# A change to a kernel

A Trainium2 kernel in Tile for eight cores. Each change is traced through the code before it is run; then its result is given, and at the end why.

## The inputs

From the reference program:

~~~python
kernel_name = 'mk_perceiver_d1_seqx_r4_670a15'
~~~

The reference program's inputs, by name, type and shape, before any split over the cores:

~~~text
x: bfloat16 [4, 256, 256]
ctx_1024: bfloat16 [4, 4096, 256]
L0_xattn_w1_w: bfloat16 [256, 256]
L0_xattn_w1_b: bfloat16 [256]
L0_xattn_w2_w: bfloat16 [256, 512]
L0_xattn_w2_b: bfloat16 [256]
L0_attn_q_w: bfloat16 [256, 256]
L0_attn_q_b: bfloat16 [256]
L0_attn_k_w: bfloat16 [256, 256]
L0_attn_k_b: bfloat16 [256]
L0_attn_v_w: bfloat16 [256, 256]
L0_attn_v_b: bfloat16 [256]
L0_attn_o_w: bfloat16 [256, 256]
L0_attn_o_b: bfloat16 [256]
L0_ffn_gate_w: bfloat16 [8, 256]
L0_ffn_wg: bfloat16 [8, 1024, 256]
L0_ffn_wu: bfloat16 [8, 1024, 256]
L0_ffn_wd: bfloat16 [8, 256, 1024]
~~~

## The kernel

This version passes the check below. Parts that the changes do not touch are left out, as marked.

~~~python
import ml_dtypes
import numpy as np
from concourse import bass, mybir
from concourse.replica_groups import get_hbm_peer
BF = mybir.dt.bfloat16
F32 = mybir.dt.float32
I32 = mybir.dt.int32
ACTF = mybir.ActivationFunctionType
OP = mybir.AluOpType
AX = mybir.AxisListType
GROUPS = [list(range(8))]
NEG = -1.0e30
CAP = 64
def input_shard_spec():
    pair = ("core_a", "core_b")
    return {
        "x": (pair, None, None),
        "ctx_1024": (pair, "hbm", None),
    }
def kernel(tc, ins, outs):
    nc = tc.nc
    PE = nc.tensor
    V = nc.vector
    A = nc.scalar
    G = nc.gpsimd
# ... lines 26 to 32 stand in the diff
    ok = (k[None, :] >= q[:, None]) & (k[None, :] <= q[:, None] + 64)
    first = ok & ((blk[:, None] == 1) | (k[None, :] >= 64))
    mask_np = np.where(np.stack([first, ok]), 0.0, NEG).astype(ml_dtypes.bfloat16)
    const_d = nc.inline_tensor(const_np, name="const_tab")
    mask_d = nc.inline_tensor(mask_np, name="mask_tab")
    with (
        tc.tile_pool(name="sb", bufs=1) as sb,
        tc.tile_pool(name="wk", bufs=2) as wk,
        tc.tile_pool(name="pS", bufs=2, space=bass.MemoryType.PSUM) as pS,
        tc.tile_pool(name="pT", bufs=4, space=bass.MemoryType.PSUM) as pT,
    ):
        def T(shape, dt, name):
            return sb.tile(shape, dt, name=name)
        def ps2(name="s"):
            return pS.tile([128, 1024], F32, name=name, tag="s")
        def ps(name="m"):
            return pT.tile([128, 512], F32, name=name, tag="t")
        def pt(name="t"):
            return pT.tile([128, 512], F32, name=name, tag="t")[:].bitcast(BF)
# ... lines 52 to 58 stand in the diff
        A.dma_start(out=cst[:, 0:128], in_=const_d[:, 0:128])
        xin = ins["x"][0]
        nc.sync.dma_start(out=x_bf[:, 0, :], in_=xin[bass.ds(half * 128, 128), :])
        nc.sync.dma_start(out=x_bf[:, 1, :], in_=xin[bass.ds(128 - half * 128, 128), :])
        A.dma_start(out=w1n[:], in_=ins["L0_xattn_w1_w"].rearrange("(n p) d -> p n d", p=128))
        csrc = ins["ctx_1024"][0].rearrange("(n p) d -> p n d", p=128)
        for i in range(4):
            (A if i == 0 else nc.sync).dma_start(out=ctx[:, 4 * i : 4 * i + 4, :], in_=csrc[:, 4 * i : 4 * i + 4, :])
        b1r = T([2, 128], BF, "b1r")
        G.dma_start(out=b1r[:], in_=ins["L0_xattn_w1_b"].rearrange("(n p) -> n p", p=128))
        w2n = T([128, 2, 512], BF, "w2n")
        G.dma_start(out=w2n[:], in_=ins["L0_xattn_w2_w"].rearrange("(n p) d -> p n d", p=128))
        wn = {}
# ... lines 72 to 78 stand in the diff
        wun = T([128, 8, 256], BF, "wun")
        wdn = T([128, 2, 1024], BF, "wdn")
        wsrc = {nm: ins[f"L0_ffn_{nm}"] for nm in ("wg", "wu", "wd")}
        def expert_view(nm, e):
# ... lines 83 to 100 stand in the diff
        tri = cst[:, 128:256]
        iota = cst[:, 256:384]
        ones = T([128, 128], BF, "ones")
        V.memset(ones[:], 1.0)
        one = ones[0:1, :]
        epsb = T([128, 1], F32, "epsb")
        V.memset(epsb[:], 1e-5)
        def tr(dst, src):
            PE.transpose(dst, src, ident[0 : src.shape[0], 0 : src.shape[0]])
        def rstd(src, nm):
            st = wk.tile([128, 6], F32, name="st" + nm)
            mv = wk.tile([128, 2], F32, name="mv" + nm)
            rs = wk.tile([128, 1], F32, name="rs" + nm)
            V.bn_stats(out=st[:], in_=src)
            V.bn_aggr(out=mv[:], in_=st[:])
            A.activation(rs[:], mv[:, 1:2], ACTF.Ln, bias=epsb[:, 0:1])
            A.activation(rs[:], rs[:], ACTF.Exp, scale=-0.5)
            return mv, rs
        def layernorm(src, dst, nm):
            mv, rs = rstd(src, nm)
            V.tensor_scalar(dst, src, mv[:, 0:1], rs[:, 0:1], OP.subtract, OP.mult)
        def wtrans(src, nm, ncol):
            p = pt(nm)
            for dc in range(ncol // 128):
                for oc in range(2):
                    tr(p[:, dc * 256 + oc * 128 : dc * 256 + oc * 128 + 128], src[:, oc, dc * 128 : dc * 128 + 128])
            return p
        h1 = T([128, 2, 256], BF, "h1")
        w1T = T([128, 2, 256], BF, "w1T")
# ... lines 130 to 137 left out
        cv = T([128, 2, 2], F32, "cv")
# ... lines 139 to 141 left out
        zA = T([128, 130], F32, "zA")
        zB = T([128, 128], F32, "zB")
        rA = T([128, 130], F32, "rA")
        rB = T([128, 128], F32, "rB")
        zs = {1: zA[:].bitcast(BF)[:, 0:256], 0: zB[:].bitcast(BF)}
        zr = {0: rA[:].bitcast(BF)[:, 0:256], 1: rB[:].bitcast(BF)}
        w2T = T([128, 4, 256], BF, "w2T")
        base = T([128, 2, 256], BF, "base")
        units = [(1, 0), (1, 1), (0, 0), (0, 1)]
        cps, sps, pr, ptp, prT, ozp, oTt, z0 = {}, {}, {}, {}, {}, {}, {}, {}
        def ctx_mm(i):
            cps[i] = pt("cp")
            for dc in range(2):
                for j in range(4):
                    tr(cps[i][:, dc * 512 + j * 128 : dc * 512 + j * 128 + 128], ctx[:, 4 * i + j, dc * 128 : dc * 128 + 128])
        def ctx_cp(i, dc, op):
            op(ctxT[:, dc, 512 * i : 512 * i + 512], cps[i][:, 512 * dc : 512 * dc + 512])
        def s_mm(u):
            t, kh = units[u]
            sps[u] = ps2()
            for c in range(2):
                for dc in range(2):
                    k0 = 1024 * kh + 512 * c
                    PE.matmul(sps[u][:, 512 * c : 512 * c + 512], lhsT=bfT[:, dc, t * 128 : t * 128 + 128], rhs=ctxT[:, dc, k0 : k0 + 512], start=dc == 0, stop=dc == 1)
        def s_max(u):
            t, kh = units[u]
            V.tensor_reduce(negm[:, t, kh : kh + 1], sps[u][:], AX.X, OP.max, negate=True)
        def s_exp(u, c):
            t, kh = units[u]
            if c == 0:
                pr[u] = wk.tile([128, 8, 128], BF, name="pr")
            A.activation(
                pr[u][:, 4 * c : 4 * c + 4, :].rearrange("p a b -> p (a b)"), sps[u][:, 512 * c : 512 * c + 512], ACTF.Exp,
                bias=negm[:, t, kh : kh + 1], accum_out=ssum[:, t, kh, c : c + 1],
            )
        def stats(t):
            V.tensor_tensor(negM[:, t : t + 1], negm[:, t, 0:1], negm[:, t, 1:2], OP.min)
            A.activation(av[:, t, :], negm[:, t, :], ACTF.Exp, bias=negM[:, t : t + 1], scale=-1.0)
            V.tensor_mul(ssum[:, t], av[:, t, :].unsqueeze(2).to_broadcast([128, 2, 2]), ssum[:, t])
            V.tensor_reduce(stot[:, t : t + 1], ssum[:, t].rearrange("p a b -> p (a b)"), AX.X, OP.add)
            V.reciprocal(rtot[:, t : t + 1], stot[:, t : t + 1])
            V.tensor_scalar_mul(cv[:, t, :], av[:, t, :], rtot[:, t : t + 1])
            A.activation(lse[:, 1 - t : 2 - t], stot[:, t : t + 1], ACTF.Ln)
            V.tensor_sub(zA[:, 129 - t : 130 - t], lse[:, 1 - t : 2 - t], negM[:, t : t + 1])
        def pt_mm(u, c):
            if c == 0:
                ptp[u] = pt("pp")
                prT[u] = wk.tile([128, 8, 128], BF, name="prT")
            for j in range(4 * c, 4 * c + 4):
                tr(ptp[u][:, j * 128 : j * 128 + 128], pr[u][:, j, :])
        def pt_cp(u, c, op):
            op(prT[u][:, 4 * c : 4 * c + 4, :].rearrange("p a b -> p (a b)"), ptp[u][:, 512 * c : 512 * c + 512])
        def o_mm(u):
            t, kh = units[u]
            ozp[u] = ps("oz")
            for dc in range(2):
                for j in range(8):
                    PE.matmul(ozp[u][:, dc * 128 : dc * 128 + 128], lhsT=ctx[:, 8 * kh + j, dc * 128 : dc * 128 + 128], rhs=prT[u][:, j, :], start=j == 0, stop=j == 7)
            oTt[u] = wk.tile([128, 2, 128], BF, name="oT")
        def o_cp(u):
            A.copy(oTt[u][:].rearrange("p a b -> p (a b)"), ozp[u][:, 0:256])
        def z_mm(u):
            for dc in range(2):
                PE.matmul(ozp[u][:, 256:512], lhsT=oTt[u][:, dc, :], rhs=w2T[:, 2 + dc, :], start=dc == 0, stop=dc == 1)
        def z_out(u):
            t, kh = units[u]
            if kh == 0:
                z0[t] = wk.tile([128, 256], F32, name="z0")
                A.mul(z0[t][:], ozp[u][:, 256:512], cv[:, t, 0:1])
            else:
                V.scalar_tensor_tensor(zs[t], ozp[u][:, 256:512], cv[:, t, 1:2], z0[t][:], OP.mult, OP.add)
        def send(dst, src, stream):
            with tc.collective(replica_groups=GROUPS, shared_outs=[dst[:]], sems=1, stream=stream) as cc:
                (recv,) = cc.sems
                for arm in tc.SwitchCoreId(engines=[mybir.EngineType.Pool], n=128):
                    peer = get_hbm_peer(arm.pa)
                    cc.remote_dma(
                        dst[:], src[:], remote_sem=recv, pid=peer.peer_pid,
                        routing_id=peer.peer_routing_id, dma_engine_mask=peer.peer_dma_mask,
                    )
                cc.wait_inc(recv, 16, acquire=[dst[:]])
        def make_base(t):
            p = ps("bs")
            PE.matmul(p[:, 0:256], lhsT=one, rhs=b2r[:], start=True, stop=False)
# ... lines 226 to 231 stand in the diff
            p = wtrans(w1n, "w1p", 256)
            AC(w1T[:].rearrange("p a b -> p (a b)"), p[:, 0:512])
            ctx_mm(0)
            ln = {t: rstd(x_bf[:, t, :], f"a{t}") for t in (1, 0)}
            ctx_cp(0, 0, AC)
            for t in (1, 0):
                V.tensor_scalar(h1[:, t, :], x_bf[:, t, :], ln[t][0][:, 0:1], ln[t][1][:, 0:1], OP.subtract, OP.mult)
            ctx_cp(0, 1, AC)
            ctx_mm(1)
            hp = pt()
            for t in (1, 0):
                for dc in range(2):
                    tr(hp[:, dc * 256 + t * 128 : dc * 256 + t * 128 + 128], h1[:, t, dc * 128 : dc * 128 + 128])
            bp = ps()
            for t in (1, 0):
                tt = slice(t * 128, t * 128 + 128)
                DV(h1T[:, :, tt], hp[:, 0:512].rearrange("p (a b) -> p a b", a=2)[:, :, tt])
                for kc in range(2):
                    for dc in range(2):
                        PE.matmul(bp[:, kc * 256 + t * 128 : kc * 256 + t * 128 + 128], lhsT=w1T[:, dc, kc * 128 : kc * 128 + 128], rhs=h1T[:, dc, tt], start=dc == 0, stop=dc == 1)
                if t == 1:
                    p = pt()
                    tr(p[:, 0:2], b1r[:])
                    DV(b1c[:], p[:, 0:2])
                for kc in range(2):
                    V.tensor_scalar(bfT[:, kc, tt], bp[:, kc * 256 + t * 128 : kc * 256 + t * 128 + 128], b1c[:, kc : kc + 1], 1.0 / 16.0, OP.add, OP.mult)
                if t == 1:
                    ctx_cp(1, 0, AC)
                    ctx_cp(1, 1, AC)
# ... lines 261 to 272 left out
            p = wtrans(w2n, "w2p", 512)
            AC(w2T[:].rearrange("p a b -> p (a b)"), p[:])
            pt_mm(0, 0)
            pt_mm(0, 1)
            pt_cp(0, 0, DV)
            pt_cp(0, 1, DV)
            s_exp(1, 0)
            s_mm(2)
            s_exp(1, 1)
            s_max(2)
            o_mm(0)
            o_cp(0)
            pt_mm(1, 0)
            pt_mm(1, 1)
            pt_cp(1, 0, DV)
            pt_cp(1, 1, DV)
            s_mm(3)
            stats(1)
            s_exp(2, 0)
            s_exp(2, 1)
            z_mm(0)
            z_out(0)
            s_max(3)
            o_mm(1)
            o_cp(1)
            pt_mm(2, 0)
            pt_mm(2, 1)
            pt_cp(2, 0, DV)
            pt_cp(2, 1, DV)
            z_mm(1)
            s_exp(3, 0)
# ... lines 304 to 309 stand in the diff
            pt_mm(3, 1)
            pt_cp(3, 0, DV)
# ... lines 312 to 509 stand in the diff
                xe[:].rearrange("p r c s -> p r (c s)"), xs[:].rearrange("p e c s -> p e (c s)"),
# ... lines 511 to 537 stand in the diff
                pp = ps2("gu")
                pg, pu = pp[:, 0:512], pp[:, 512:1024]
            else:
                pg, pu = ps("g")[:], ps("u")[:]
            for w, dst in ((wgT, pg), (wuT, pu)):
                for hc in range(2):
                    PE.matmul(dst, lhsT=w[:, hc, ic * 128 : ic * 128 + 128], rhs=xe[:, :, hc, :].rearrange("p r (c s) -> p c r s", s=16), start=hc == 0, stop=hc == 1)
            sg = wk.tile([128, 512], BF, name="sg")
            A.activation(sg[:], pg, ACTF.Silu)
            V.tensor_mul(hid[:, ic, :], sg[:], pu)
        ys = T([128, 4, 256], BF, "ys")
        ye = T([128, 4, 256], BF, "ye")
        for c in range(4):
            p = ps()
            for ic in range(8):
                PE.matmul(p[:, 0:256], lhsT=hid[:, ic, 128 * c : 128 * c + 128], rhs=wdT[:, ic, :], start=ic == 0, stop=ic == 7)
            (V.tensor_copy if c % 2 == 0 else A.copy)(ys[:, c, :], p[:, 0:256])
        for k in range(2):
            part = ye[:, 2 * k : 2 * k + 2, :]
            with tc.collective(replica_groups=GROUPS, shared_outs=[part], sems=1, stream=f"ret{k}") as cc:
# ... lines 558 to 596 stand in the diff
        fin = T([128, 256], BF, "fin")
        V.tensor_add(fin[:], p[:, 0:256], x2[:])
        allr = T([128, 8, 256], BF, "allr")
        osrc = outs[0][:, :, :].flatten().rearrange("(r p f) -> p r f", r=8, p=128)
        for k in range(2):
            part = allr[64 * k : 64 * k + 64]
            with tc.collective(replica_groups=GROUPS, shared_outs=[part], sems=1, stream=f"gath{k}") as cc:
                (recv,) = cc.sems
                inc = cc.remote_dma_broadcast_einops(part, fin[64 * k : 64 * k + 64, :], remote_sem=recv, repeat="R p f -> S p R f")
                cc.wait_inc(recv, inc, acquire=[part])
            (nc.sync if k == 0 else A).dma_start(out=osrc[64 * k : 64 * k + 64], in_=part)
~~~

## The check

Each version is built for the chip and then run in the instruction-level simulator with its race detector on. The run must end, and the outputs must be finite and agree with the reference within bounds. A version can fail by a data race, a semaphore race, a deadlock, NaN or inf, wrong values, a read of memory that it has not written, or a refusal by the build. The simulator fills memory that was never written with NaN and refuses most reads of bytes that still belong to an earlier tile. Tile gives a tile its slot at its first write; tiles of one tag take their slots in the order in which the code first writes them, while other ready work may be reordered; a deadlock over slots is found when the kernel is built.

## Change 1, to the kernel above

~~~diff
--- before.py
+++ after.py
@@ -26,7 +26,9 @@
     ident_np = np.eye(128, dtype=np.float32)
     tri_np = np.triu(np.ones((128, 128), np.float32), 1)
     iota_np = np.tile(np.arange(1, 129, dtype=np.float32)[None, :], (128, 1))
-    const_np = np.concatenate([ident_np, tri_np, iota_np], axis=1).astype(ml_dtypes.bfloat16)
+    parity = (np.arange(128) // 16) % 2
+    par_np = np.stack([1 - parity, parity], axis=1).astype(np.float32)
+    const_np = np.concatenate([ident_np, tri_np, iota_np, par_np], axis=1).astype(ml_dtypes.bfloat16)
     q = np.arange(128) % 64
     blk = np.arange(128) // 64
     k = np.arange(128)
@@ -52,7 +54,7 @@
         A.preload_act_table_set("natural_log_exp_and_others")
         pid = nc.sync.partition_id()
         half = pid % 2
-        cst = T([128, 384], BF, "cst")
+        cst = T([128, 386], BF, "cst")
         x_bf = T([128, 2, 256], BF, "x_bf")
         w1n = T([128, 2, 256], BF, "w1n")
         ctx = T([128, 16, 256], BF, "ctx")
@@ -72,7 +74,7 @@
         for nm in ("q", "k", "v", "o"):
             wn[nm] = T([128, 2, 256], BF, "wn_" + nm)
             G.dma_start(out=wn[nm][:], in_=ins[f"L0_attn_{nm}_w"].rearrange("(n p) d -> p n d", p=128))
-        nc.sync.dma_start(out=cst[:, 128:384], in_=const_d[:, 128:384])
+        nc.sync.dma_start(out=cst[:, 128:386], in_=const_d[:, 128:386])
         mask = T([128, 128], BF, "mask")
         nc.sync.dma_start(out=mask[:], in_=mask_d[bass.ds(half, 1), :, :].rearrange("a p k -> (a p) k"))
         wgn = T([128, 8, 256], BF, "wgn")
@@ -83,18 +85,13 @@
             return wsrc[nm][bass.ds(e, 1), :, :].rearrange("a (n p) d -> p (a n) d", p=128)
         for nm, dst in (("wg", wgn), ("wu", wun), ("wd", wdn)):
             nc.sync.dma_start(out=dst[:], in_=expert_view(nm, pid))
-        brow = T([10, 128], BF, "brow")
-        G.memset(brow[:], 0.0)
+        brow = T([6, 128], BF, "brow")
         b2r = T([1, 256], BF, "b2r")
         obr = T([1, 256], BF, "obr")
         gaten = T([8, 256], BF, "gaten")
         G.dma_start(out=b2r[:], in_=ins["L0_xattn_w2_b"].rearrange("(a n) -> a n", a=1))
-        G.dma_start(out=brow[0:2, :], in_=ins["L0_attn_v_b"].rearrange("(n p) -> n p", p=128))
-        for r, nm in ((2, "q"), (6, "k")):
-            G.dma_start(
-                out=brow[r : r + 4, :].rearrange("g (j d) -> g j d", d=32)[:, :, 0:16],
-                in_=ins[f"L0_attn_{nm}_b"].rearrange("(g j d) -> g j d", g=4, d=16),
-            )
+        for r, nm in ((0, "v"), (2, "q"), (4, "k")):
+            G.dma_start(out=brow[r : r + 2, :], in_=ins[f"L0_attn_{nm}_b"].rearrange("(n p) -> n p", p=128))
         G.dma_start(out=obr[:], in_=ins["L0_attn_o_b"].rearrange("(a n) -> a n", a=1))
         G.dma_start(out=gaten[:], in_=ins["L0_ffn_gate_w"][:, :])
         ident = cst[:, 0:128]
@@ -226,6 +223,71 @@
             for dc in range(2):
                 PE.matmul(p[:, 0:256], lhsT=h1T[:, dc, t * 128 : t * 128 + 128], rhs=w2T[:, dc, :], start=False, stop=dc == 1)
             V.tensor_add(base[:, t, :], p[:, 0:256], x_bf[:, t, :])
+        wgT = T([128, 2, 1024], BF, "wgT")
+        wuT = T([128, 2, 1024], BF, "wuT")
+        wdT = T([128, 8, 256], BF, "wdT")
+        wT = {nm: T([128, 2, 256], BF, "wT_" + nm) for nm in ("q", "k", "v", "o")}
+        gT = T([128, 2, 8], BF, "gT")
+        pm = T([128, 2], F32, "pm")
+        bcol = T([128, 6], F32, "bcol")
+        bvb = T([128, 2], BF, "bvb")
+        bq = T([128, 2], F32, "bq")
+        bqm = T([128, 2], F32, "bqm")
+        obr2 = T([1, 256], BF, "obr2")
+        cb = T([128, 2], F32, "cb")
+        wp = T([128, 2], F32, "wp")
+        wo = T([128, 2], F32, "wo")
+        wc = T([128, 1], F32, "wc")
+        pre = T([128, 2, 256], F32, "pre")
+        x1 = T([128, 2, 256], BF, "x1")
+        h2 = T([128, 2, 256], BF, "h2")
+        h2T = T([128, 2, 192], BF, "h2T")
+        QT = T([128, 2, 2, 128], BF, "QT")
+        KT = T([128, 2, 192], BF, "KT")
+        Va = T([128, 2, 16, 32], BF, "Va")
+        G.memset(Va[:], 1.0)
+        nm4 = T([128, 4, 4], BF, "nm4")
+        Pw = T([128, 4, 4, 128], BF, "Pw")
+        PwT = T([128, 16, 128], BF, "PwT")
+        rec = T([128, 16, 1], F32, "rec")
+        att = T([128, 16, 16], BF, "att")
+        attT = T([128, 2, 128], BF, "attT")
+        x2 = T([128, 256], BF, "x2")
+        x2T = T([128, 2, 128], BF, "x2T")
+        h3 = T([128, 256], BF, "h3")
+        top = T([128, 8], F32, "top")
+        sel = T([128, 8], BF, "sel")
+        pos = T([128, 8], F32, "pos")
+        S0 = T([128, 8, CAP], BF, "S0")
+        nv1 = T([128, 1], F32, "nv1")
+        ew = T([128, 8], F32, "ew")
+        den = T([128, 1], F32, "den")
+        wgt = T([128, 8], F32, "wgt")
+        wov = T([128, 8], F32, "wov")
+        cntf = T([1, 1], F32, "cntf")
+        cnti = T([1, 1], I32, "cnti")
+        W0 = T([128, 4, 8, 16], BF, "W0")
+        W0T = T([128, 4, 128], BF, "W0T")
+        xs = T([128, 8, 2, CAP], BF, "xs")
+        xe = T([128, 8, 2, CAP], BF, "xe")
+        gsum = T([8, 1], F32, "gsum")
+        gcen = T([8, 256], BF, "gcen")
+        def weight(nm, op, *args):
+            p = wtrans(wn[nm], "wp", 256)
+            op(wT[nm][:].rearrange("p a b -> p (a b)"), p[:, 0:512], *args)
+        def expert_piece(k, ops=None):
+            expert_part(k, (wgn, wun, wdn), (wgT, wuT, wdT), ops or (A.copy, A.copy))
+        def expert_part(k, raw, dst, ops):
+            p = pt("ep")
+            src, out, m = raw[k // 2], dst[k // 2], k % 2
+            for i in range(8):
+                if k < 4:
+                    tr(p[:, i * 128 : i * 128 + 128], src[:, i, m * 128 : m * 128 + 128])
+                else:
+                    tr(p[:, i * 128 : i * 128 + 128], src[:, i % 2, (4 * m + i // 2) * 128 : (4 * m + i // 2) * 128 + 128])
+            for h in range(2):
+                view = out[:, m, 512 * h : 512 * h + 512] if k < 4 else out[:, 4 * m + 2 * h : 4 * m + 2 * h + 2, :].rearrange("p a b -> p (a b)")
+                ops[h](view, p[:, 512 * h : 512 * h + 512])
         DV, AC = V.tensor_copy, A.copy
         eng = mybir.EngineType
         with tc.manual_schedule(engines={eng.PE, eng.Activation, eng.DVE}):
@@ -304,6 +366,7 @@
             s_exp(3, 1)
             z_out(1)
             stats(0)
+            send(rA, zA, "pairA")
             o_mm(2)
             o_cp(2)
             pt_mm(3, 0)
@@ -312,198 +375,189 @@
             pt_cp(3, 1, DV)
             z_mm(2)
             z_out(2)
+            V.tensor_reduce(gsum[:], gaten[:], AX.X, OP.add)
+            V.tensor_scalar_mul(gsum[:], gsum[:], -1.0 / 256.0)
+            V.tensor_scalar_add(gcen[:], gaten[:], gsum[:, 0:1])
             make_base(0)
             o_mm(3)
+            weight("q", A.mul, 0.25)
             o_cp(3)
             make_base(1)
+            weight("k", A.copy)
+            for t in range(2):
+                V.tensor_sub(cb[:, t : t + 1], zA[:, 129 - t : 130 - t], rA[:, 128 + t : 129 + t])
+            V.tensor_scalar_min(cb[:], cb[:], 80.0)
+            A.activation(cb[:], cb[:], ACTF.Exp)
+            V.tensor_scalar_add(wp[:], cb[:], 1.0)
+            V.reciprocal(wp[:], wp[:])
+            V.tensor_mul(wo[:], wp[:], cb[:])
+            V.tensor_mul(wc[:], wo[:, 0:1], cv[:, 0, 1:2])
+            V.scalar_tensor_tensor(pre[:, 0, :], zr[0], wp[:, 0:1], base[:, 0, :], OP.mult, OP.add)
+            V.scalar_tensor_tensor(pre[:, 0, :], z0[0][:], wo[:, 0:1], pre[:, 0, :], OP.mult, OP.add)
             z_mm(3)
             z_out(3)
-        send(rA, zA, "pairA")
-        send(rB, zB, "pairB")
-        bcol = T([128, 10], F32, "bcol")
-        p = pt()
-        tr(p[:, 0:10], brow[:])
-        V.tensor_copy(bcol[:], p[:, 0:10])
-        V.tensor_scalar_mul(bcol[:, 2:6], bcol[:, 2:6], 0.25)
-        wT = {}
-        for nm in ("q", "k"):
-            wT[nm] = T([128, 2, 16, 32], BF, "wT_" + nm)
-            G.memset(wT[nm][:], 0.0)
-            p = wtrans(wn[nm], "wp", 256)
-            src = p[:, 0:512].rearrange("p (a h d) -> p a h d", a=2, d=16)
-            for dc in range(2):
-                if nm == "q":
-                    A.mul(wT[nm][:, dc, :, 0:16], src[:, dc], 0.25)
-                else:
-                    A.copy(wT[nm][:, dc, :, 0:16], src[:, dc])
-        for nm in ("v", "o"):
-            wT[nm] = T([128, 2, 256], BF, "wT_" + nm)
-            p = wtrans(wn[nm], "wp", 256)
-            A.copy(wT[nm][:].rearrange("p a b -> p (a b)"), p[:, 0:512])
-        gT = T([128, 2, 8], BF, "gT")
-        p = pt()
-        for dc in range(2):
-            tr(p[:, dc * 8 : dc * 8 + 8], gaten[:, dc * 128 : dc * 128 + 128])
-        V.tensor_copy(gT[:].rearrange("p a b -> p (a b)"), p[:, 0:16])
-        sw = [ps2("sw") for _ in range(2)]
-        sb_ = [sw[j // 2][:, 512 * (j % 2) : 512 * (j % 2) + 512] for j in range(4)]
-        for j in range(4):
-            PE.matmul(sb_[j], lhsT=ident, rhs=mask[:].unsqueeze(1).to_broadcast([128, 4, 128]), start=True, stop=True)
-        cb = T([128, 2], F32, "cb")
-        for t in range(2):
-            V.tensor_sub(cb[:, t : t + 1], zA[:, 129 - t : 130 - t], rA[:, 128 + t : 129 + t])
-        V.tensor_scalar_min(cb[:], cb[:], 80.0)
-        A.activation(cb[:], cb[:], ACTF.Exp)
-        V.tensor_scalar_add(cb[:], cb[:], 1.0)
-        V.reciprocal(cb[:], cb[:])
-        x1 = T([128, 2, 256], BF, "x1")
-        h2 = T([128, 2, 256], BF, "h2")
-        h2T = T([128, 2, 192], BF, "h2T")
-        dz = T([128, 2, 256], BF, "dz")
-        p = pt()
-        for t in range(2):
-            V.tensor_add(base[:, t, :], base[:, t, :], zs[t])
-        for t in range(2):
-            V.tensor_sub(dz[:, t, :], zr[t], zs[t])
-            V.scalar_tensor_tensor(x1[:, t, :], dz[:, t, :], cb[:, t : t + 1], base[:, t, :], OP.mult, OP.add)
-            layernorm(x1[:, t, :], h2[:, t, :], "b")
-            for dc in range(2):
-                tr(p[:, dc * 256 + t * 128 : dc * 256 + t * 128 + 128], h2[:, t, dc * 128 : dc * 128 + 128])
-            if t == 0:
-                V.tensor_copy(h2T[:, :, 64:192], p[:, 0:512].rearrange("p (a b) -> p a b", a=2)[:, :, 0:128])
-            else:
-                V.tensor_copy(h2T[:, :, 0:64], p[:, 0:512].rearrange("p (a b) -> p a b", a=2)[:, :, 192:256])
-        QT = T([128, 4, 128], BF, "QT")
-        KT = T([128, 4, 192], BF, "KT")
-        p = ps()
-        for g in range(4):
-            for dc in range(2):
-                PE.matmul(p[:, g * 128 : g * 128 + 128], lhsT=wT["q"][:, dc, 4 * g : 4 * g + 4, :], rhs=h2T[:, dc, 64:192], start=dc == 0, stop=dc == 1)
-        V.tensor_add(QT[:], p[:].rearrange("p (g n) -> p g n", g=4), bcol[:, 2:6].unsqueeze(2).to_broadcast([128, 4, 128]))
-        for gg in range(2):
-            p = ps()
-            for g in range(2):
+            send(rB, zB, "pairB")
+            V.scalar_tensor_tensor(x1[:, 0, :], ozp[3][:, 256:512], wc[:, 0:1], pre[:, 0, :], OP.mult, OP.add)
+            V.scalar_tensor_tensor(pre[:, 1, :], zs[1], wo[:, 1:2], base[:, 1, :], OP.mult, OP.add)
+            weight("v", A.copy)
+            weight("o", A.copy)
+            gp = pt()
+            for dc in range(2):
+                tr(gp[:, dc * 8 : dc * 8 + 8], gcen[:, dc * 128 : dc * 128 + 128])
+            A.copy(gT[:].rearrange("p a b -> p (a b)"), gp[:, 0:16])
+            sw = [ps2("sw") for _ in range(2)]
+            sb_ = [sw[j // 2][:, 512 * (j % 2) : 512 * (j % 2) + 512] for j in range(4)]
+            for j in range(4):
+                PE.matmul(sb_[j], lhsT=ident, rhs=mask[:].unsqueeze(1).to_broadcast([128, 4, 128]), start=True, stop=True)
+            bp = pt()
+            tr(bp[:, 0:6], brow[:])
+            expert_piece(0)
+            ln = {0: rstd(x1[:, 0, :], "b0")}
+            expert_piece(1)
+            V.tensor_copy(pm[:], cst[:, 384:386])
+            V.tensor_copy(bcol[:], bp[:, 0:6])
+            V.tensor_copy(bvb[:], bp[:, 0:2])
+            V.tensor_scalar(h2[:, 0, :], x1[:, 0, :], ln[0][0][:, 0:1], ln[0][1][:, 0:1], OP.subtract, OP.mult)
+            hp = pt()
+            for dc in range(2):
+                tr(hp[:, dc * 256 : dc * 256 + 128], h2[:, 0, dc * 128 : dc * 128 + 128])
+            hv = hp[:, 0:512].rearrange("p (a b) -> p a b", a=2)
+            V.tensor_copy(h2T[:, :, 64:192], hv[:, :, 0:128])
+            V.scalar_tensor_tensor(x1[:, 1, :], zr[1], wp[:, 1:2], pre[:, 1, :], OP.mult, OP.add)
+            ln[1] = rstd(x1[:, 1, :], "b1")
+            V.tensor_scalar_mul(bq[:], bcol[:, 2:4], 0.25)
+            V.tensor_scalar_mul(bqm[:], bq[:], pm[:, 1:2])
+            qp = ps("qp")
+            for c in range(2):
                 for dc in range(2):
-                    PE.matmul(p[:, g * 192 : g * 192 + 192], lhsT=wT["k"][:, dc, 8 * gg + 4 * g : 8 * gg + 4 * g + 4, :], rhs=h2T[:, dc, :], start=dc == 0, stop=dc == 1)
-            V.tensor_add(
-                KT[:, 2 * gg : 2 * gg + 2, :], p[:, 0:384].rearrange("p (g n) -> p g n", g=2),
-                bcol[:, 6 + 2 * gg : 8 + 2 * gg].unsqueeze(2).to_broadcast([128, 2, 192]),
+                    PE.matmul(qp[:, c * 128 : c * 128 + 128], lhsT=wT["q"][:, dc, c * 128 : c * 128 + 128], rhs=h2T[:, dc, 64:192], start=dc == 0, stop=dc == 1)
+            V.tensor_scalar(h2[:, 1, :], x1[:, 1, :], ln[1][0][:, 0:1], ln[1][1][:, 0:1], OP.subtract, OP.mult)
+            kp = ps("kp")
+            kv = kp[:, 0:384].rearrange("p (a b) -> p a b", a=2)
+            for c in range(2):
+                for dc in range(2):
+                    PE.matmul(kv[:, c, 64:192], lhsT=wT["k"][:, dc, c * 128 : c * 128 + 128], rhs=h2T[:, dc, 64:192], start=dc == 0, stop=dc == 1)
+            for dc in range(2):
+                tr(hp[:, dc * 256 + 128 : dc * 256 + 256], h2[:, 1, dc * 128 : dc * 128 + 128])
+            V.tensor_copy(h2T[:, :, 0:64], hv[:, :, 192:256])
+            for c in range(2):
+                A.activation(QT[:, c, 1, :], qp[:, c * 128 : c * 128 + 128], ACTF.Identity, bias=bqm[:, c : c + 1], scale=pm[:, 1:2])
+                V.tensor_scalar(QT[:, c, 0, :], qp[:, c * 128 : c * 128 + 128], bq[:, c : c + 1], pm[:, 0:1], OP.add, OP.mult)
+            for c in range(2):
+                for dc in range(2):
+                    PE.matmul(kv[:, c, 0:64], lhsT=wT["k"][:, dc, c * 128 : c * 128 + 128], rhs=h2T[:, dc, 0:64], start=dc == 0, stop=dc == 1)
+            V.tensor_scalar_add(KT[:, 0, :], kv[:, 0, :], bcol[:, 4:5])
+            A.activation(KT[:, 1, :], kv[:, 1, :], ACTF.Identity, bias=bcol[:, 5:6])
+            for j in range(4):
+                for c in range(2):
+                    for e in range(2):
+                        for sq in range(2):
+                            PE.matmul(
+                                sb_[j][sq * 64 : sq * 64 + 64, (2 * c + e) * 128 : (2 * c + e) * 128 + 128],
+                                lhsT=QT[32 * j : 32 * j + 32, c, e, sq * 64 : sq * 64 + 64],
+                                rhs=KT[32 * j : 32 * j + 32, c, sq * 64 : sq * 64 + 128],
+                                start=False, stop=True, skip_group_check=True,
+                            )
+            vp = ps("vp")
+            for sq in (1, 0):
+                for dc in range(2):
+                    PE.matmul(vp[:, sq * 256 : sq * 256 + 256], lhsT=h2T[:, dc, sq * 64 : sq * 64 + 128], rhs=wT["v"][:, dc, :], start=dc == 0, stop=dc == 1)
+            for sq in range(2):
+                A.copy(Va[:, sq, :, 0:16], vp[:, sq * 256 : sq * 256 + 256].rearrange("p (h d) -> p h d", d=16))
+            wpt = {}
+            def w_sub(j):
+                PE.matmul(sb_[j], lhsT=ident, rhs=nm4[:, j, :].unsqueeze(2).to_broadcast([128, 4, 128]), start=False, stop=True, skip_group_check=True)
+                A.activation(Pw[:, j].rearrange("p a b -> p (a b)"), sb_[j], ACTF.Exp)
+            def w_tr(j, op):
+                if j % 2 == 0:
+                    wpt[j // 2] = pt("wpt")
+                q0 = 512 * (j % 2)
+                for g in range(4):
+                    tr(wpt[j // 2][:, q0 + g * 128 : q0 + g * 128 + 128], Pw[:, j, g, :])
+                op(PwT[:, 4 * j : 4 * j + 4, :].rearrange("p a b -> p (a b)"), wpt[j // 2][:, q0 : q0 + 512])
+            def w_pv(j):
+                for g in range(4):
+                    hd = 8 * (g // 2) + 2 * j + g % 2
+                    for sq in range(2):
+                        PE.matmul(po[sq * 64 : sq * 64 + 64, hd, 0:17], lhsT=PwT[:, 4 * j + g, sq * 64 : sq * 64 + 64], rhs=Va[:, sq, hd, 0:17], start=True, stop=True)
+            for j in range(4):
+                V.tensor_reduce(nm4[:, j, :], sb_[j].rearrange("p (g n) -> p g n", g=4), AX.X, OP.max, negate=True)
+            obp = ps("obp")
+            for dc in range(2):
+                PE.matmul(obp[0:1, 0:256], lhsT=bvb[:, dc : dc + 1], rhs=wT["o"][:, dc, :], start=dc == 0, stop=dc == 1)
+            w_sub(0)
+            w_sub(1)
+            w_tr(0, A.copy)
+            w_sub(2)
+            w_tr(1, V.tensor_copy)
+            w_sub(3)
+            po = ps("pw")[:].rearrange("p (h d) -> p h d", d=32)
+            w_pv(0)
+            w_tr(2, V.tensor_copy)
+            w_pv(1)
+            V.tensor_add(obr2[:], obp[0:1, 0:256], obr[:])
+            w_tr(3, V.tensor_copy)
+            w_pv(2)
+            w_pv(3)
+            expert_piece(2)
+            V.reciprocal(rec[:], po[:, :, 16:17])
+            V.tensor_mul(att[:], po[:, :, 0:16], rec[:].to_broadcast([128, 16, 16]))
+            px = ps("px")
+            PE.matmul(px[:, 0:256], lhsT=ident, rhs=x1[:, 0, :], start=True, stop=False)
+            PE.matmul(px[:, 0:256], lhsT=one, rhs=obr2[:], start=False, stop=False)
+            ap_ = pt()
+            for dc in range(2):
+                tr(ap_[:, dc * 128 : dc * 128 + 128], att[:].rearrange("p h d -> p (h d)")[:, dc * 128 : dc * 128 + 128])
+            V.tensor_copy(attT[:].rearrange("p a b -> p (a b)"), ap_[:, 0:256])
+            for dc in range(2):
+                PE.matmul(px[:, 0:256], lhsT=attT[:, dc, :], rhs=wT["o"][:, dc, :], start=False, stop=dc == 1)
+            A.copy(x2[:], px[:, 0:256])
+            ln3 = rstd(px[:, 0:256], "c")
+            xp = pt()
+            for dc in range(2):
+                tr(xp[:, dc * 128 : dc * 128 + 128], x2[:, dc * 128 : dc * 128 + 128])
+            V.tensor_copy(x2T[:].rearrange("p a b -> p (a b)"), xp[:, 0:256])
+            expert_piece(3)
+            pl = ps("pl")
+            for dc in range(2):
+                PE.matmul(pl[:, 0:8], lhsT=x2T[:, dc, :], rhs=gT[:, dc, :], start=dc == 0, stop=dc == 1)
+            V.tensor_scalar(h3[:], x2[:], ln3[0][:, 0:1], ln3[1][:, 0:1], OP.subtract, OP.mult)
+            V.max(out=top[:], in_=pl[:, 0:8])
+            V.tensor_scalar(sel[:], pl[:, 0:8], top[:, 1:2], None, OP.is_ge)
+            PE.matmul(pl[:, 8:16], lhsT=tri, rhs=sel[:], start=True, stop=True)
+            PE.matmul(pl[0:1, 16:24], lhsT=ones[:, 0:1], rhs=sel[:], start=True, stop=True)
+            V.tensor_scalar(nv1[:], top[:, 0:1], ln3[1][:, 0:1], -1.0, OP.mult, OP.mult)
+            A.activation(ew[:], pl[:, 0:8], ACTF.Exp, bias=nv1[:, 0:1], scale=ln3[1][:, 0:1])
+            expert_piece(4)
+            V.scalar_tensor_tensor(pos[:], pl[:, 8:16], 1.0, sel[:], OP.add, OP.mult)
+            dp = [ps("dp") for _ in range(2)]
+            for hh in range(2):
+                V.tensor_tensor(
+                    S0[:, 4 * hh : 4 * hh + 4, :], iota[:, 0:CAP].unsqueeze(1).to_broadcast([128, 4, CAP]),
+                    pos[:, 4 * hh : 4 * hh + 4].unsqueeze(2).to_broadcast([128, 4, CAP]), OP.is_equal,
+                )
+                for hc in range(2):
+                    PE.matmul(dp[hc][:, 256 * hh : 256 * hh + 256], lhsT=h3[:, hc * 128 : hc * 128 + 128], rhs=S0[:, 4 * hh : 4 * hh + 4, :].rearrange("p e s -> p (e s)"), start=True, stop=True)
+            V.tensor_copy(xs[:, :, 0, :], dp[0][:].rearrange("p (e s) -> p e s", e=8))
+            A.copy(xs[:, :, 1, :], dp[1][:].rearrange("p (e s) -> p e s", e=8))
+            V.tensor_reduce(cntf[:], pl[0:1, 16:24], AX.X, OP.max)
+            V.tensor_copy(cnti[:], cntf[:])
+            V.tensor_mul(wgt[:], ew[:], sel[:])
+            V.tensor_reduce(den[:], wgt[:], AX.X, OP.add)
+            V.reciprocal(den[:], den[:])
+            V.tensor_scalar_mul(wgt[:], wgt[:], den[:, 0:1])
+            V.tensor_scalar(wov[:], pos[:], float(CAP), None, OP.is_gt)
+            V.tensor_mul(wov[:], wov[:], wgt[:])
+            V.tensor_mul(
+                W0[:].rearrange("p c e s -> p e c s"), S0[:].rearrange("p e (c s) -> p e c s", s=16),
+                wgt[:].unsqueeze(2).unsqueeze(3).to_broadcast([128, 8, 4, 16]),
             )
-        Va = T([128, 2, 16, 32], BF, "Va")
-        G.memset(Va[:], 1.0)
-        p = ps()
-        for s in range(2):
-            for dc in range(2):
-                PE.matmul(p[:, s * 256 : s * 256 + 256], lhsT=h2T[:, dc, s * 64 : s * 64 + 128], rhs=wT["v"][:, dc, :], start=dc == 0, stop=dc == 1)
-        for s in range(2):
-            A.copy(Va[:, s, :, 0:16], p[:, s * 256 : s * 256 + 256].rearrange("p (h d) -> p h d", d=16))
-        nm4 = T([128, 4, 4], BF, "nm4")
-        Pw = T([128, 4, 4, 128], BF, "Pw")
-        for j in range(4):
-            for g in range(4):
-                for s in range(2):
-                    PE.matmul(
-                        sb_[j][s * 64 : s * 64 + 64, g * 128 : g * 128 + 128],
-                        lhsT=QT[32 * j : 32 * j + 32, g, s * 64 : s * 64 + 64],
-                        rhs=KT[32 * j : 32 * j + 32, g, s * 64 : s * 64 + 128],
-                        start=False, stop=True, skip_group_check=True,
-                    )
-        for j in range(4):
-            V.tensor_reduce(nm4[:, j, :], sb_[j].rearrange("p (g n) -> p g n", g=4), AX.X, OP.max, negate=True)
-            PE.matmul(sb_[j], lhsT=ident, rhs=nm4[:, j, :].unsqueeze(2).to_broadcast([128, 4, 128]), start=False, stop=True, skip_group_check=True)
-            A.activation(Pw[:, j].rearrange("p a b -> p (a b)"), sb_[j], ACTF.Exp)
-        PwT = T([128, 16, 128], BF, "PwT")
-        for c in range(2):
-            p = pt()
-            for i in range(8):
-                tr(p[:, i * 128 : i * 128 + 128], Pw[:, 2 * c + i // 4, i % 4, :])
-            (V.tensor_copy if c == 0 else A.copy)(PwT[:, 8 * c : 8 * c + 8, :].rearrange("p a b -> p (a b)"), p[:])
-        po = ps("pw")[:].rearrange("p (h d) -> p h d", d=32)
-        for j in range(4):
-            for g in range(4):
-                hd = 4 * g + j
-                for s in range(2):
-                    PE.matmul(
-                        po[s * 64 : s * 64 + 64, hd, 0:17],
-                        lhsT=PwT[:, 4 * j + g, s * 64 : s * 64 + 64],
-                        rhs=Va[:, s, hd, 0:17], start=True, stop=True,
-                    )
-        rec = T([128, 16, 1], F32, "rec")
-        V.reciprocal(rec[:], po[:, :, 16:17])
-        att = T([128, 16, 16], BF, "att")
-        V.tensor_mul(att[:], po[:, :, 0:16], rec[:].to_broadcast([128, 16, 16]))
-        attT = T([128, 2, 128], BF, "attT")
-        p = pt()
-        for dc in range(2):
-            tr(p[:, dc * 128 : dc * 128 + 128], att[:].rearrange("p h d -> p (h d)")[:, dc * 128 : dc * 128 + 128])
-        for dc in range(2):
-            V.tensor_scalar_add(attT[:, dc, :], p[:, dc * 128 : dc * 128 + 128], bcol[:, dc : dc + 1])
-        p = ps()
-        PE.matmul(p[:, 0:256], lhsT=one, rhs=obr[:], start=True, stop=False)
-        for dc in range(2):
-            PE.matmul(p[:, 0:256], lhsT=attT[:, dc, :], rhs=wT["o"][:, dc, :], start=False, stop=dc == 1)
-        x2 = T([128, 256], BF, "x2")
-        V.tensor_add(x2[:], p[:, 0:256], x1[:, 0, :])
-        h3 = T([128, 256], BF, "h3")
-        layernorm(x2[:], h3[:], "c")
-        h3T = T([128, 2, 128], BF, "h3T")
-        p = pt()
-        for dc in range(2):
-            tr(p[:, dc * 128 : dc * 128 + 128], h3[:, dc * 128 : dc * 128 + 128])
-        V.tensor_copy(h3T[:].rearrange("p a b -> p (a b)"), p[:, 0:256])
-        pl = ps()
-        for dc in range(2):
-            PE.matmul(pl[:, 0:8], lhsT=h3T[:, dc, :], rhs=gT[:, dc, :], start=dc == 0, stop=dc == 1)
-        lg = T([128, 8], F32, "lg")
-        V.tensor_copy(lg[:], pl[:, 0:8])
-        top = T([128, 8], F32, "top")
-        V.max(out=top[:], in_=lg[:])
-        sel = T([128, 8], BF, "sel")
-        V.tensor_scalar(sel[:], lg[:], top[:, 1:2], None, OP.is_ge)
-        pp = ps()
-        PE.matmul(pp[:, 0:8], lhsT=tri, rhs=sel[:], start=True, stop=True)
-        pos = T([128, 8], F32, "pos")
-        V.scalar_tensor_tensor(pos[:], pp[:, 0:8], 1.0, sel[:], OP.add, OP.mult)
-        S0 = T([128, 8, CAP], BF, "S0")
-        V.tensor_tensor(
-            S0[:], iota[:, 0:CAP].unsqueeze(1).to_broadcast([128, 8, CAP]),
-            pos[:].unsqueeze(2).to_broadcast([128, 8, CAP]), OP.is_equal,
-        )
-        nv1 = T([128, 1], F32, "nv1")
-        V.tensor_scalar_mul(nv1[:], top[:, 0:1], -1.0)
-        ew = T([128, 8], F32, "ew")
-        ew_i = A.activation(ew[:], lg[:], ACTF.Exp, bias=nv1[:, 0:1])
-        den = T([128, 1], F32, "den")
-        wgt = T([128, 8], F32, "wgt")
-        V.tensor_mul(wgt[:], ew[:], sel[:])
-        V.tensor_reduce(den[:], wgt[:], AX.X, OP.add)
-        V.reciprocal(den[:], den[:])
-        V.tensor_scalar_mul(wgt[:], wgt[:], den[:, 0:1])
-        wgT = T([128, 2, 1024], BF, "wgT")
-        wuT = T([128, 2, 1024], BF, "wuT")
-        wdT = T([128, 8, 256], BF, "wdT")
-        def expert_transpose(g, u, d, gt, ut, dt_):
-            for src, dst in ((g, gt), (u, ut)):
-                for hc in range(2):
-                    p = pt("ep")
-                    for ic in range(8):
-                        tr(p[:, ic * 128 : ic * 128 + 128], src[:, ic, hc * 128 : hc * 128 + 128])
-                    V.tensor_copy(dst[:, hc, 0:512], p[:, 0:512])
-                    A.copy(dst[:, hc, 512:1024], p[:, 512:1024])
-            for c in range(2):
-                p = pt("ep")
-                for i in range(4):
-                    for hc in range(2):
-                        tr(p[:, i * 256 + hc * 128 : i * 256 + hc * 128 + 128], d[:, hc, (4 * c + i) * 128 : (4 * c + i) * 128 + 128])
-                V.tensor_copy(dt_[:, 4 * c : 4 * c + 2, :].rearrange("p a b -> p (a b)"), p[:, 0:512])
-                A.copy(dt_[:, 4 * c + 2 : 4 * c + 4, :].rearrange("p a b -> p (a b)"), p[:, 512:1024])
-        expert_transpose(wgn, wun, wdn, wgT, wuT, wdT)
-        xs = T([128, 8, 2, CAP], BF, "xs")
-        xe = T([128, 8, 2, CAP], BF, "xe")
-        for hc in range(2):
-            p = ps()
-            PE.matmul(p[:], lhsT=h3[:, hc * 128 : hc * 128 + 128], rhs=S0[:].rearrange("p e s -> p (e s)"), start=True, stop=True)
-            (V.tensor_copy if hc == 0 else A.copy)(xs[:, :, hc, :], p[:].rearrange("p (e s) -> p e s", e=8))
+            A.preload_act_table_set("silu_and_others")
+            expert_piece(5)
+            wtp = pt()
+            for c in range(4):
+                tr(wtp[:, c * 128 : c * 128 + 128], W0[:, c].rearrange("p e s -> p (e s)"))
+            A.copy(W0T[:].rearrange("p a b -> p (a b)"), wtp[:, 0:512])
         with tc.collective(replica_groups=GROUPS, shared_outs=[xe[:]], sems=1, stream="disp") as cc:
             (recv,) = cc.sems
             inc = cc.remote_dma_broadcast_einops(
@@ -511,27 +565,39 @@
                 remote_sem=recv, rearrange="R p S f -> S p R f",
             )
             cc.wait_inc(recv, inc, acquire=[xe[:]])
-        with tc.issue_after(ew_i.ins):
-            A.preload_act_table_set("silu_and_others")
-        W0 = T([128, 4, 8, 16], BF, "W0")
-        V.tensor_mul(
-            W0[:].rearrange("p c e s -> p e c s"), S0[:].rearrange("p e (c s) -> p e c s", s=16),
-            wgt[:].unsqueeze(2).unsqueeze(3).to_broadcast([128, 8, 4, 16]),
-        )
-        W0T = T([128, 4, 128], BF, "W0T")
-        p = pt()
-        for c in range(4):
-            tr(p[:, c * 128 : c * 128 + 128], W0[:, c].rearrange("p e s -> p (e s)"))
-        A.copy(W0T[:].rearrange("p a b -> p (a b)"), p[:, 0:512])
-        wov = T([128, 8], F32, "wov")
-        V.tensor_scalar(wov[:], pos[:], float(CAP), None, OP.is_gt)
-        V.tensor_mul(wov[:], wov[:], wgt[:])
-        cntf = T([1, 1], F32, "cntf")
-        cnti = T([1, 1], I32, "cnti")
-        p = ps()
-        PE.matmul(p[0:1, 0:8], lhsT=ones[:, 0:1], rhs=sel[:], start=True, stop=True)
-        V.tensor_reduce(cntf[:], p[0:1, 0:8], AX.X, OP.max)
-        V.tensor_copy(cnti[:], cntf[:])
+        cnt = nc.values_load(cnti[0:1, 0:1], engines=[eng.PE, eng.Activation, eng.DVE, eng.SP, eng.Pool], min_val=0, max_val=128)
+        with tc.If(cnt > CAP):
+            h3T2 = T([128, 2, 128], BF, "h3T2")
+            acc = T([128, 256], F32, "acc")
+            V.tensor_copy(acc[:], x2[:])
+            p = pt()
+            for dc in range(2):
+                tr(p[:, dc * 128 : dc * 128 + 128], h3[:, dc * 128 : dc * 128 + 128])
+            V.tensor_copy(h3T2[:].rearrange("p a b -> p (a b)"), p[:, 0:256])
+            for e in range(8):
+                raw = {}
+                for nm, shape in (("wg", [128, 8, 256]), ("wu", [128, 8, 256]), ("wd", [128, 2, 1024])):
+                    raw[nm] = wk.tile(shape, BF, name="raw_" + nm)
+                    nc.sync.dma_start(out=raw[nm][:], in_=wsrc[nm][e].rearrange("(n p) d -> p n d", p=128))
+                gt = wk.tile([128, 2, 1024], BF, name="ov_g")
+                ut = wk.tile([128, 2, 1024], BF, name="ov_u")
+                dt_ = wk.tile([128, 8, 256], BF, name="ov_d")
+                for k in range(6):
+                    expert_part(k, (raw["wg"], raw["wu"], raw["wd"]), (gt, ut, dt_), (V.tensor_copy, A.copy))
+                hd_ = wk.tile([128, 8, 128], BF, name="ov_h")
+                for ic in range(8):
+                    pg, pu = ps("g"), ps("u")
+                    for w, dst in ((gt, pg), (ut, pu)):
+                        for hc in range(2):
+                            PE.matmul(dst[:, 0:128], lhsT=w[:, hc, ic * 128 : ic * 128 + 128], rhs=h3T2[:, hc, :], start=hc == 0, stop=hc == 1)
+                    sg = wk.tile([128, 128], BF, name="ov_s")
+                    A.activation(sg[:], pg[:, 0:128], ACTF.Silu)
+                    V.tensor_mul(hd_[:, ic, :], sg[:], pu[:, 0:128])
+                p = ps()
+                for ic in range(8):
+                    PE.matmul(p[:, 0:256], lhsT=hd_[:, ic, :], rhs=dt_[:, ic, :], start=ic == 0, stop=ic == 7)
+                V.scalar_tensor_tensor(acc[:], p[:, 0:256], wov[:, e : e + 1], acc[:], OP.mult, OP.add)
+            V.tensor_copy(x2[:], acc[:])
         hid = T([128, 8, 512], BF, "hid")
         for ic in range(8):
             if ic % 2 == 0:
@@ -558,39 +624,6 @@
                 (recv,) = cc.sems
                 inc = cc.remote_dma_broadcast_einops(part, ys[:, 2 * k : 2 * k + 2, :], remote_sem=recv, rearrange="R (S p) c f -> S (R p) c f")
                 cc.wait_inc(recv, inc, acquire=[part])
-        eng = mybir.EngineType
-        cnt = nc.values_load(cnti[0:1, 0:1], engines=[eng.PE, eng.Activation, eng.DVE, eng.SP, eng.Pool], min_val=0, max_val=128)
-        with tc.If(cnt > CAP):
-            h3T2 = T([128, 2, 128], BF, "h3T2")
-            acc = T([128, 256], F32, "acc")
-            V.tensor_copy(acc[:], x2[:])
-            p = pt()
-            for dc in range(2):
-                tr(p[:, dc * 128 : dc * 128 + 128], h3[:, dc * 128 : dc * 128 + 128])
-            V.tensor_copy(h3T2[:].rearrange("p a b -> p (a b)"), p[:, 0:256])
-            for e in range(8):
-                raw = {}
-                for nm, shape in (("wg", [128, 8, 256]), ("wu", [128, 8, 256]), ("wd", [128, 2, 1024])):
-                    raw[nm] = wk.tile(shape, BF, name="raw_" + nm)
-                    nc.sync.dma_start(out=raw[nm][:], in_=wsrc[nm][e].rearrange("(n p) d -> p n d", p=128))
-                gt = wk.tile([128, 2, 1024], BF, name="ov_g")
-                ut = wk.tile([128, 2, 1024], BF, name="ov_u")
-                dt_ = wk.tile([128, 8, 256], BF, name="ov_d")
-                expert_transpose(raw["wg"], raw["wu"], raw["wd"], gt, ut, dt_)
-                hd_ = wk.tile([128, 8, 128], BF, name="ov_h")
-                for ic in range(8):
-                    pg, pu = ps("g"), ps("u")
-                    for w, dst in ((gt, pg), (ut, pu)):
-                        for hc in range(2):
-                            PE.matmul(dst[:, 0:128], lhsT=w[:, hc, ic * 128 : ic * 128 + 128], rhs=h3T2[:, hc, :], start=hc == 0, stop=hc == 1)
-                    sg = wk.tile([128, 128], BF, name="ov_s")
-                    A.activation(sg[:], pg[:, 0:128], ACTF.Silu)
-                    V.tensor_mul(hd_[:, ic, :], sg[:], pu[:, 0:128])
-                p = ps()
-                for ic in range(8):
-                    PE.matmul(p[:, 0:256], lhsT=hd_[:, ic, :], rhs=dt_[:, ic, :], start=ic == 0, stop=ic == 7)
-                V.scalar_tensor_tensor(acc[:], p[:, 0:256], wov[:, e : e + 1], acc[:], OP.mult, OP.add)
-            V.tensor_copy(x2[:], acc[:])
         p = ps()
         for c in range(4):
             PE.matmul(p[:, 0:256], lhsT=W0T[:, c, :], rhs=ye[:, c, :], start=c == 0, stop=c == 3)
~~~

### Trace

1. Hunks in order.
 - Constants: `const_np` gains two parity columns. `cst` becomes `[128, 386]` and its second DMA takes `128:386`.
 - Biases: `brow` shrinks from 10 rows to 6, loses its memset, and is filled by three DMAs.
 - Declarations: most tiles move above `tc.manual_schedule`. `weight`, `expert_piece` and `expert_part` are new.
 - `send(rA, zA, "pairA")` follows `stats(0)`, inside the manual block.
 - Attention, gating and dispatch packing move into the manual block. They use pT tag "t" (4 banks) and pS tag "s" (2 tiles of 2 banks). New algebra: merge weights `wp`/`wo`, parity-masked `QT`, v bias folded into `obr2`, centred gate `gcen`.
 - The overflow `If` moves ahead of the expert FFN. The old copy after the return collectives goes.

2. Constants and biases. The numpy widths are 128+128+128+2 = 386. The DMA `cst[:, 128:386]` from `const_d[:, 128:386]` matches, and `iota` is still `cst[:, 256:384]`. Is any row of `brow` unwritten, now that the memset is gone? `for r, nm in ((0, "v"), (2, "q"), (4, "k"))` writes rows 0-1, 2-3 and 4-5, each with 2×128 values. All six rows are written. `tr(bp[:, 0:6], brow[:])` uses `ident[0:6, 0:6]`. Columns 0-1 are v, 2-3 q and 4-5 k, and the readers take `bp[:, 0:2]`, `bcol[:, 2:4]`, `bcol[:, 4:5]` and `bcol[:, 5:6]`. This closes.

3. Pair A. Is `zA` complete when it is sent? `z_out(1)` writes `zs[1]`, which is columns 0-127 as fp32. `stats(1)` writes column 128 and `stats(0)` column 129. All 130 precede `send(rA, ...)`. `send(rB, zB, ...)` follows `z_out(3)`, which writes all of `zB`. On receive, `rA[:, 128 + t]` pairs with the own column `129 - t`. The peer holds the halves swapped, so its t=1 (column 128) is the own t=0. That agrees.

4. Can the two sends inside the block hang? DVE waits for `rA` at `cb`, then does `pre`, and only later `z_out(3)`, which feeds pair B. Pair A needs only values from before `cb`, on both peers, and the Pool wait for pair A is met without pair B. There is no cycle. How the builder treats `SwitchCoreId` on Pool inside a block managing PE, Activation and DVE is not visible in the printed lines, so nothing is concluded from it.

5. Merge algebra. The old form is base + zs + (zr − zs)/(1+e). The new form has `wp` = 1/(1+e) and `wo` = wp·e, giving zr·wp + zs·wo + base, which is the same. For t=0, zs is expanded: `z0[0]` times `wo` plus `ozp[3][:, 256:512]` times `wc` = wo·cv[0,1]. `z_out(3)` forms exactly that sum, so the split is right. The cap of 80 gives e near 5.5e34, so wp is near 1.8e-35, still a normal fp32 value, and no inf arises. `pre[:, 1, :]` takes `zs[1]`, already scaled by `cv`. `base` is no longer updated in place, so nothing is added twice.

6. Slots of tag "t". First writes run: oz2, ptp3, bs0, oz3, q, bs1, k, v, o, gp, bp, ep0, ep1, hp, qp, kp, vp, obp, wpt0, pw, wpt1, ep2, px, ap, xp, ep3, pl, ep4, dp0, dp1, ep5, wtp. Taking the strictest case, each tile waits for the one four before.
 - q needs oz2, last read in `z_out(2)`: earlier.
 - v needs oz3, last read by the `x1[:, 0, :]` line: just before `weight("v", ...)`.
 - qp needs bp, read by `bcol` and `bvb`: before it.
 - obp needs hp, last read by `h2T[:, :, 0:64]`: before.
 - pw needs kp, read by both KT lines: before.
 - ep2 needs obp, read by `obr2`: before `w_tr(3, ...)`.
 - px needs wpt0 and ap needs pw, both read earlier, the latter by `att`.
 - pl needs px, last read by `bn_stats` in `rstd(px...)`: before.
 - dp0 needs xp and dp1 needs ep3: both earlier.
 - ep5 needs pl, last read by `cntf`: before.
 Every release stands earlier in code order, so no engine waits on its own later work.

7. Tag "s": the two `sw` tiles reuse the slots of `sps[2]` and `sps[3]`, last read by `s_exp(3, 1)`, far earlier. They end at `w_sub(3)`, before `ps2("gu")`. `z0`, two slots in wk, has only two tiles.

8. Masked scores. Chunk c holds heads 8c to 8c+7, 16 rows each. Rows 32j..32j+31 hold heads 8c+2j and 8c+2j+1. `QT[:, c, 0]` keeps even 16-row groups and `QT[:, c, 1]` odd ones, through `pm`. The other head's K rows are multiplied by zero. Output column block g = 2c+e is head 8c+2j+e, and `w_pv` uses `hd = 8 * (g // 2) + 2 * j + g % 2`. For j=0, g=0: 0. For j=1, g=3: 11 = 8+2+1. For j=3, g=3: 15. All agree. Query scaling: weights and bias both carry 0.25. The parity-1 form q·pm+bq·pm equals (q+bq)·pm.

9. PSUM bits. The mask matmul sets the bits of each whole `sb_[j]` bank, so the scores and `w_sub` with `start=False` add, as the Trainium skill's PSUM page states. Each j has its own bank, so score matmuls of different row tiles never share one. In `kp`, is finished data lost when `kv[:, c, 0:64]` is started later? The same page says starting clears bits, not data, and the earlier groups have closed. The same holds for `pl[:, 8:16]`, `pl[0:1, 16:24]` and the dp halves. `px` stays open while `ap_` is transposed, but in another bank.

10. Late reads. `h2T[:, :, 64:192]` is written before the q and right-hand k matmuls; `0:64` is written from `hv[:, :, 192:256]` after the second transposes and before the rest of k and v. `Va` is memset by Pool, then overwritten in 0:16, and column 16 stays 1. `obr2`: bv times Wo plus the o bias. Normalised attention sums to one, so folding bv is exact. `obr2` is written before the `px` matmul.

11. Operand rules. Each V line takes one PSUM tensor at most: `att` uses `po` with SBUF `rec`, and `obr2` uses `obp` with `obr`. No added G instruction touches PSUM. `V.max` reads 8 fp32 columns. Pointer-scalar pairs (`bq`, `pm`) are both F32. `A.copy(x2...)` and `bn_stats` read the same `px` bank on two engines; Tile serialises the pair.

12. Gate. `gcen` subtracts each expert's mean over 256, so x2·gcen equals (x2−mean)·g. A positive rstd keeps the top-2 order, and `ew` applies rstd as scale with bias −top·rstd. Does bf16 rounding of `gcen` and `x2` flip a choice? The old path rounded `h3` to bf16; the error is of comparable size, so near ties could change, but nothing makes it certain. This stays a residual risk.

13. Expert pieces. k=0..3: `src[:, i, m*128...]` for 8 i into `out[:, m, :]`, 1024 columns. k=4,5: i=0 gives hc 0, block 4m; i=7 gives hc 1, block 4m+3, at column 896 = 3·256+128, matching the wdT layout. All six pieces are issued before the FFN.

14. The `If`. `cnti` is written from `pl[0:1, 16:24]` in the manual block. `wov`, `h3`, `x2` and the raw weights exist by then. The `If` updates `x2` before `fin` reads it. The dispatch wait is complete on its own, and the return collectives follow in the same order on each core. The Silu table was preloaded after the last Exp, and Copy is in every set.

15. Weighing. No certain fault was found. The riskiest new access is the early `rA` read at `cb` under fixed engine order, closed by `send(rA, zA, "pairA")` standing after `stats(0)` and needing nothing later. The remaining doubts are gate ties and the collective inside the manual block. A pass is forecast.

Verdict before the run: it passes the check (chance of passing: 80 in 100).

### Result

The version passed the check.

## Why change 1 passed

A near version read memory that it had not written, or went out of bounds:

~~~text
concourse.bass_interp.WorkerFailure: Worker process crashed during simulation: 1 (exit code 1), 2 (exit code 1), 3 (exit code 1), 4 (exit code 1), 5 (exit code 1), 6 (exit code 1), 7 (exit code 1), 8 (exit code 1)
Worker 1 raised RuntimeError: Attempt to read data for sbuf tensor rA_172 (id: 42) accessed memory that's uninitialized
(The other workers' errors are in this exception's `raised`, and on stderr.)
~~~

From that version to this one:

~~~diff
--- before.py
+++ after.py
@@ -367,4 +367,5 @@
             z_out(1)
             stats(0)
+            send(rA, zA, "pairA")
             o_mm(2)
             o_cp(2)
@@ -396,4 +397,5 @@
             z_mm(3)
             z_out(3)
+            send(rB, zB, "pairB")
             V.scalar_tensor_tensor(x1[:, 0, :], ozp[3][:, 256:512], wc[:, 0:1], pre[:, 0, :], OP.mult, OP.add)
             V.scalar_tensor_tensor(pre[:, 1, :], zs[1], wo[:, 1:2], base[:, 1, :], OP.mult, OP.add)
@@ -557,6 +559,4 @@
                 tr(wtp[:, c * 128 : c * 128 + 128], W0[:, c].rearrange("p e s -> p (e s)"))
             A.copy(W0T[:].rearrange("p a b -> p (a b)"), wtp[:, 0:512])
-        send(rA, zA, "pairA")
-        send(rB, zB, "pairB")
         with tc.collective(replica_groups=GROUPS, shared_outs=[xe[:]], sems=1, stream="disp") as cc:
             (recv,) = cc.sems
~~~

The most fragile point is the first use of peer data, now inside the manually ordered block: `V.tensor_sub(cb[:, t : t + 1], zA[:, 129 - t : 130 - t], rA[:, 128 + t : 129 + t])`. `send(rA, zA, "pairA")` stands before it, and after `stats(0)`, which writes the last column of `zA`. Its `cc.wait_inc(recv, 16, acquire=[dst[:]])` executes nothing itself; it makes later accesses to `rA` on this core wait for the count. That settled rule decides the case: the announcement must precede the read in code order.

The near version kept both sends after `A.copy(W0T[:]...)`, past every read of `rA` and `rB`. Its message, "sbuf tensor rA_172 ... accessed memory that's uninitialized", follows: the `cb` read stood before the announcement in code order, so nothing made it wait for a delivery, and it met unwritten memory. The message does not name the reading instruction. The `cb` subtraction is the likely one, being the first printed read of `rA`.

Pair B keeps the same order. `z_out(3)` completes `zB`, `send(rB, zB, "pairB")` follows, and the first read of `zr[1]`, in the `x1[:, 1, :]` line, comes later.

Placing `send(rA, ...)` before the DVE work of `cb` makes no cycle either: its source `zA` needs nothing from the peer.

On a chip. No chip run of this version is shown, and a pass in the simulator leaves that open.

The trace in hindsight. The forecast was right. Steps 3 and 4 decided it: `zA` and `zB` are complete when sent, and `cb` waits for `rA`. Step 15 names the riskiest access, yet closes it with "standing after `stats(0)` and needing nothing later". That covers the source and a cycle; the near version's fault turns on the send standing before the `cb` read, which no step states.

Step 4 is false in "the Pool wait for pair A is met": `cc.wait_inc(recv, 16, acquire=[dst[:]])` uses the default, so Pool executes no wait for the count; later accesses to `rA` are held. Recounting steps 6, 8 and 13 gives their slots, heads and columns.

The pass settles step 4's doubt about a collective in the manual block, and step 12's gate ties for the inputs checked.

To carry over. When received data is read earlier in a kernel, check that the collective whose `acquire=` names that buffer also stands before the first read, and after the last write of its source.
